# A change to a kernel

A Trainium2 kernel in raw Bass. Each change is traced through the code before it is run; then its result is given, and at the end why.

## The inputs

From the reference program:

~~~python
kernel_name = 'mk_xattn_seq_d1_seqx_r8_e6c2ed'
_drawn_inputs = setup_inputs
def setup_inputs(seed: int=0):
    np.random.seed(seed)
    _w = jnp.asarray
    def _rec_inputs():
        import jax
        import jax.numpy as jnp
        _rk = jax.random.key(seed)
        x = -0.0002928 + 1 * jax.random.normal(jax.random.fold_in(_rk, 1), (16, 100, 128), jnp.float32)
        _lenS = 100 - jax.random.randint(jax.random.fold_in(_rk, 7), (16,), 0, max(1, 100 // 4) + 1, jnp.int32)
        _lenS2 = 1444 - jax.random.randint(jax.random.fold_in(_rk, 8), (16,), 0, max(1, 1444 // 4) + 1, jnp.int32)
        _ctx_1024P = jax.random.normal(jax.random.fold_in(_rk, 11), (16, 16, 128), jnp.float32)
        _ctx_1024c = jax.random.dirichlet(jax.random.fold_in(_rk, 511), 0.3 * jnp.ones((16,), jnp.float32), (16, 1444))
        _ctx_1024t = jnp.einsum('bsk,bkd->bsd', _ctx_1024c, _ctx_1024P)
        _ctx_1024t = _ctx_1024t * jax.lax.rsqrt(jnp.mean(jnp.square(_ctx_1024t)) + 1e-12) * 0.953939
        ctx_1024 = -1.39393e-06 + 0.999914 * (_ctx_1024t + 0.3 * jax.random.normal(jax.random.fold_in(_rk, 611), (16, 1444, 128), jnp.float32))
        return (x, ctx_1024)
    x, ctx_1024 = _rec_inputs()
    def _L0_xattn_setup():
        import jax, jax.numpy as jnp
        import numpy as np
        B, L, D_E = (2, 256, 128)
        H, D_Q = (16, 64)
        EPS = 1e-05
        key = jax.random.key(seed)
        ks = jax.random.split(key, 12)
        s_in = 1.0 / np.sqrt(D_E)
        s_mid = 1.0 / np.sqrt(H * D_Q)
        return {'pre_q': jax.random.normal(ks[0], (B, L, D_E), jnp.float32), 'pre_k': jax.random.normal(ks[1], (B, L, D_E), jnp.float32), 'Wq': jax.random.normal(ks[2], (D_E, H * D_Q), jnp.float32) * s_in, 'bq': jnp.zeros((H * D_Q,), jnp.float32), 'Wk': jax.random.normal(ks[3], (D_E, H * D_Q), jnp.float32) * s_in, 'bk': jnp.zeros((H * D_Q,), jnp.float32), 'Wv': jax.random.normal(ks[4], (D_E, H * D_Q), jnp.float32) * s_in, 'bv': jnp.zeros((H * D_Q,), jnp.float32), 'Wo': jax.random.normal(ks[5], (H * D_Q, D_E), jnp.float32) * s_mid, 'bo': jnp.zeros((D_E,), jnp.float32), 'gamma': jnp.ones((D_E,), jnp.float32), 'beta': jnp.zeros((D_E,), jnp.float32)}
    _L0_xattn_all = _L0_xattn_setup()
    _L0_xattn_in = {k: v for k, v in _L0_xattn_all.items() if k in ('Wq', 'bq', 'Wk', 'bk', 'Wv', 'bv', 'Wo', 'bo', 'gamma', 'beta')}
    del _L0_xattn_all
    return {'x': x, 'ctx_1024': ctx_1024, 'L0_xattn_Wq': _L0_xattn_in['Wq'], 'L0_xattn_bq': _L0_xattn_in['bq'], 'L0_xattn_Wk': _L0_xattn_in['Wk'], 'L0_xattn_bk': _L0_xattn_in['bk'], 'L0_xattn_Wv': _L0_xattn_in['Wv'], 'L0_xattn_bv': _L0_xattn_in['bv'], 'L0_xattn_Wo': _L0_xattn_in['Wo'], 'L0_xattn_bo': _L0_xattn_in['bo'], 'L0_xattn_gamma': _L0_xattn_in['gamma'], 'L0_xattn_beta': _L0_xattn_in['beta']}
def setup_inputs(seed=0):
    import zlib
    import numpy as np
    out = dict(_drawn_inputs(seed))
    spreads = {'L0_xattn_bq': (0.0, 0.417),
     'L0_xattn_bk': (0.0, 0.8),
     'L0_xattn_bv': (0.0, 0.1),
     'L0_xattn_bo': (0.0, 0.1),
     'L0_xattn_gamma': (1.0, 0.2),
     'L0_xattn_beta': (0.0, 0.1)}
    factors = {}
    for name, (base, spread) in spreads.items():
        noise = np.random.default_rng([zlib.crc32(name.encode()), seed]).standard_normal(out[name].shape)
        drawn = base * np.exp(spread * noise) if base else spread * noise
        out[name] = jnp.asarray(drawn.astype(out[name].dtype))
    for name, factor in factors.items():
        out[name] = (out[name] * factor).astype(out[name].dtype)
    return out
~~~

## The kernel

This version passes the check below. Parts that the changes do not touch are left out, as marked.

~~~python
from contextlib import ExitStack
import concourse.bass as bass
from concourse import mybir
ALU = mybir.AluOpType
ACT = mybir.ActivationFunctionType
AX = mybir.AxisListType
F32 = mybir.dt.float32
F16 = mybir.dt.float16
P = 128
HEAD_DIM = 64
EPS = 1e-5
C_RANGE = 2.0 ** 5
# ... lines 13 to 16 left out
def cross_attention_kernel(nc, x, ctx_in, Wq, bq, Wk, bk, Wv, bv, Wo, bo, gamma, beta, out):
    B, QL, D = x.shape
    KL = ctx_in.shape[1]
    H = Wq.shape[1] // HEAD_DIM
    D_H = H * HEAD_DIM
    PAIRS = H // 2
    ROWS = H * QL
    KT = -(-KL // P)
    KTAIL = KL - (KT - 1) * P
    assert 3 * KTAIL <= P and B % 2 == 0
    WHOLE, HALF = divmod(ROWS, P)
    assert HALF == P // 2
    IN_PAIR = 2 * WHOLE + 1
    MIXED = WHOLE
    SEGS = WHOLE + 1
    N = IN_PAIR * (B // 2)
# ... lines 33 to 39 stand in the diff
    HG = 4
    NG = H // HG
    XG = 4
    NX = B // XG
    RING = 8
    P32S = 2
    UNSCALES = 4
    SCALE = float(HEAD_DIM) ** -0.5
    G_AT = 1
# ... lines 49 to 69 left out
    def segments_before(n):
        pair, i = divmod(n, IN_PAIR)
        return 2 * SEGS * pair + i + (1 if i > MIXED else 0)
    def window(n):
        pair, i = divmod(n, IN_PAIR)
        return (2 * pair, i) if i < MIXED else (2 * pair + 1, i - MIXED)
    def halves(n):
        return 16 * (n // 2 + 1)
    with ExitStack() as es:
        def sb(name, shape, dt=F32):
            return es.enter_context(nc.sbuf_tensor(name, shape, dt))
        def sem(name):
            return es.enter_context(nc.semaphore(name))
# ... lines 83 to 90 stand in the diff
        ct_lo = sb("ct_lo", [P, 2, KT * P], F16)
        c_raw = sb("c_raw", [P, 2, KT, D])
        ident = sb("ident", [P, P])
        early_sb = sb("early_sb", [P, 4, PAIRS, P])
        w_t = [early_sb[:, i] for i in range(3)]
        bv_wide = early_sb[:, 3]
        a16 = early_sb[:, 0:2].rearrange("p i c e -> p (i c e)").bitcast(F16).rearrange(
            "p (h i d) -> p h i d", i=2, d=P)
        x16 = early_sb[:, 2:4].rearrange("p i c e -> p (i c e)").bitcast(F16)[:, 0:2 * B * QL].rearrange(
# ... lines 100 to 102 left out
        ax_parts = sb("ax_parts", [P, 2, NG])
        ax_max = sb("ax_max", [P, 2])
        ax_top = sb("ax_top", [P, 2])
        ax_un = sb("ax_un", [P, 2])
        ax_scale = sb("ax_scale", [P, 2])
        g_un = sb("g_un", [P, 1])
        rows_sb = sb("rows_sb", [1, 3, P])
        ones_row = sb("ones_row", [1, P])
        table = sb("table", [P, 1])
        x_sb = sb("x_sb", [QL, B, D])
        xT = sb("xT", [P, B, QL])
        a_sb = sb("a_sb", [P, H, P])
        m_sb = sb("m_sb", [P, H, P])
        gb_sb = sb("gb_sb", [P, H])
        gb_b = sb("gb_b", [P, 2, H])
        g_un_b = sb("g_un_b", [P, 2])
# ... lines 119 to 125 stand in the diff
        g_raw = sb("g_raw", [P, H, QL])
        g_hi = sb("g_hi", [P, 2, ROWS], F16)
        g_lo = sb("g_lo", [P, 2, ROWS], F16)
        p32 = sb("p32", [P, P32S, SCOREW])
        bq_pairs = sb("bq_pairs", [P, PAIRS, 2])
        nmax = sb("nmax", [P, RING])
        psums = sb("psums", [P, RING])
        rsum = sb("rsum", [P, RING])
        rinv = sb("rinv", [P, RING])
# ... lines 135 to 137 left out
        z = sb("z", [QL, 2, D])
# ... lines 139 to 143 left out
        zn = sb("zn", [QL, 2, D])
        zg = sb("zg", [QL, 2, D])
        y = sb("y", [QL, 2, D])
        ps = es.enter_context(nc.psum_tensor("ps", [P, 8, 512], F32))
        O_BANK, JOB_BANK = 6, 7
# ... lines 149 to 155 left out
        s_top = sem("context_max_spread")
        s_axt = sem("ax_max_spread")
        s_ctop = sem("context_max_on_every_partition")
# ... lines 159 to 175 left out
        s_axa = sem("ax_max")
        s_axu = sem("ax_unscale_ready")
        s_axs = sem("ax_scale_ready")
        s_16h = sem("ax_hi_ready")
        s_16s = sem("ax_scaled")
        s_16 = sem("ax_split")
# ... lines 182 to 187 left out
        s_cs = sem("context_scaled")
        s_cl = sem("context_lo_ready")
# ... lines 190 to 205 left out
        s_th = [sem(f"p_hi_transposed{i}") for i in range(2)]
        s_tl = [sem(f"p_lo_transposed{i}") for i in range(2)]
        s_pv = sem("pv_ready")
        s_ot = sem("o_t_ready")
        s_fin = sem("output_projected")
        s_z = sem("residual_added")
        s_st = sem("stats_ready")
        s_ag = sem("mean_var_ready")
        s_vp = sem("var_plus_eps_ready")
        s_rd = sem("rstd_ready")
        s_zn = sem("normed_ready")
        s_zg = sem("gamma_applied")
        s_y = sem("y_ready")
# ... lines 219 to 239 stand in the diff
        def context_landed(b):
            return 16 * LOADS * (b // 2 + 1)
        def emptied(eng, k):
            if k in BY_VECTOR:
                eng.wait_ge(s_evd, BY_VECTOR.index(k) + 1)
            else:
                eng.wait_ge(s_eva, BY_SCALAR.index(k) + 1)
        def split(bank, n, w):
            return bank[:, 0:n * w].rearrange("p (n w) -> p n w", w=w)
        block = es.enter_context(nc.Block())
        @block.sync
        def _(sp):
            def load_context(b, g):
                a, e = TG * g, min(TG * g + TG, KT - 1)
                par = b % 2
                whole = ctx_in[b:b + 1, a * P:e * P, :].rearrange("o (t p) d -> p (o t) d", p=P)
                sp.dma_start(c_raw[:, par, a:e, :], whole).then_inc(s_c[par], 16)
                if g == NT - 1:
                    tail = ctx_in[b:b + 1, (KT - 1) * P:KL, :].rearrange("o p d -> p o d")
                    for i in range(3):
                        sp.dma_start(c_raw[i * KTAIL:(i + 1) * KTAIL, par, KT - 1:KT, :], tail).then_inc(s_c[par], 16)
            for half in range(2):
                cols = slice(half * D_H // 2, (half + 1) * D_H // 2)
                sp.dma_start(w_raw[0][:, cols], Wq[:, cols]).then_inc(s_w[0][half], 16)
            sp.wait_ge(s_zero, 1)
            for g in range(NT):
                load_context(0, g)
            sp.dma_start(x_sb[:, 0:XG, :], x[0:XG, :, :].rearrange("b q d -> q b d")).then_inc(s_x[0], 16)
            for half in range(2):
                cols = slice(half * D_H // 2, (half + 1) * D_H // 2)
                sp.dma_start(w_raw[2][:, cols], Wv[:, cols]).then_inc(s_w[2][half], 16)
            for g in range(NT):
                load_context(1, g)
            sp.dma_start(x_sb[:, XG:B, :], x[XG:B, :, :].rearrange("b q d -> q b d")).then_inc(s_x[1], 16)
            def transpose_context_hi(b):
                par = b % 2
                sp.wait_ge(s_chi, NT * (b + 1))
                if b > 1:
                    sp.wait_ge(s_sc, last_tile(b - 2) + 1)
                sp.dma_start_transpose(ct_hi[:, par, :].rearrange("p (t k) -> p t k", k=P),
                                       c_hi[:, par, :, :].rearrange("p t d -> p (t d)")).then_inc(s_cth[par], 16)
            def transpose_context_lo(b):
                par = b % 2
                if b == 0:
                    sp.wait_ge(s_clf, NT)
                else:
                    sp.wait_ge(s_cl, NT * b)
                if b > 1:
                    sp.wait_ge(s_sc, last_tile(b - 2) + 1)
                sp.dma_start_transpose(ct_lo[:, par, :].rearrange("p (t k) -> p t k", k=P),
                                       c_lo[:, par, :, :].rearrange("p t d -> p (t d)")).then_inc(s_ctl[par], 16)
# ... lines 291 to 306 stand in the diff
            transpose_context_hi(0)
            transpose_context_lo(0)
            for n in range(N + 1):
                if n >= 1:
                    transpose_lo(n - 1)
                if n == N:
                    break
                transpose_hi(n)
                w, r = window(n)
                if LOAD_AT <= r < LOAD_AT + NT and w + 2 < B:
                    if r == LOAD_AT:
                        sp.wait_ge(s_chl, w + 1)
                    load_context(w + 2, r - LOAD_AT)
                if r == CT_HI_AT and w + 1 < B:
                    transpose_context_hi(w + 1)
                if r == CT_LO_AT and w + 1 < B:
                    transpose_context_lo(w + 1)
                if r == STORE_AT and w >= 2:
                    store(w - 2)
            store(B - 2)
            store(B - 1)
            for par in range(2):
                sp.wait_ge(s_out[par], 16 * (B // 2))
# ... lines 330 to 340 stand in the diff
            def project_queries(bank, b, g):
                for c in range(HG):
                    mm = pe.matmul(bank[:, c * QL:(c + 1) * QL], a_sb[:, HG * g + c, :], xT[:, b, :],
                                   start=True, stop=True)
                return mm
            def project_queries_16(bank, b, g):
                for c in range(HG):
                    for a_part, x_part in ((0, 0), (1, 0), (0, 1)):
                        mm = pe.matmul(bank[:, c * QL:(c + 1) * QL], a16[:, HG * g + c, a_part, :], x16[:, b, x_part, :],
                                       start=(a_part + x_part == 0), stop=(x_part == 1))
                return mm
            def project_out(bank, par, heads):
                for h in heads:
                    mm = pe.matmul(bank[0:QL, 0:P], o_t[:, par, h * QL:(h + 1) * QL], m_sb[:, h, :],
                                   start=(h == 0), stop=(h == H - 1), skip_group_check=True)
                return mm
            def transpose_weights(i, half, k):
                bank = take(k)
                pe.wait_ge(s_w[i][half], 16)
                for c in range(4):
                    col = (4 * half + c) * P
                    mm = pe.transpose(bank[:, c * P:(c + 1) * P], w_raw[i][:, col:col + P], ident[:, :])
                mm.then_inc(s_fill, 1)
            def transpose_x(g, k):
                bank = take(k)
                pe.wait_ge(s_x[0 if g == 0 else 1], 16)
                for c in range(XG):
                    mm = pe.transpose(bank[:, c * QL:(c + 1) * QL], x_sb[:, XG * g + c, :], ident[0:QL, 0:QL])
                return mm
            def head_products_by_two(lhs, rhs, g, k):
                even, odd = take(k), take(k + 1)
                for c in range(HG):
                    h = 2 * HG * (g // 2) + 2 * c
# ... lines 374 to 379 left out
            def head_products(lhs, rhs, g, k):
                bank = take(k)
                for c, h in enumerate(range(H)[every_other(g)]):
                    mm = pe.matmul(bank[:, c * P:(c + 1) * P], lhs[half_rows(h), h // 2, :],
                                   rhs[half_rows(h), h // 2, :], start=True, stop=True)
                mm.then_inc(s_fill, 1)
            def query_bias(bank):
                pe.wait_ge(s_bq, 32)
                for c in range(PAIRS):
                    mm = pe.matmul(bank[:, XG * QL + 2 * c:XG * QL + 2 * c + 2], w_t[1][:, c, :], bq_pairs[:, c, :],
                                   start=True, stop=True)
                return mm
            def spread(column):
                return column.to_broadcast([P, P])
            def spread_context_max(bank, b):
                pe.wait_ge(s_cm, b + 1)
                pe.matmul(bank[:, 0:P], spread(c_max[:, NT:NT + 1]), ident[:, :], start=True, stop=True).then_inc(s_top, 1)
# ... lines 397 to 403 stand in the diff
                pe.transpose(ps[:, JOB_BANK, 0:P], ident[:, :], ident[:, :])
            for half in range(2):
                for i in range(2):
                    transpose_weights(i, half, 2 * half + i)
            for k in range(4):
                emptied(pe, k)
            head_products_by_two(w_t[0], w_t[1], 0, J_A)
            query_bias(take(J_X))
            head_products_by_two(w_t[0], w_t[1], 2, J_A + 2)
            transpose_x(0, J_X).then_inc(s_fill, 1)
            spread_context_max(job_bank(J_G + 2), 0)
            for k in (J_A, J_A + 1, J_X):
                emptied(pe, k)
            for g in range(NG):
                if g == 2:
                    emptied(pe, J_A + 2)
                    emptied(pe, J_A + 3)
                    pe.wait_ge(s_ctop, 1)
                project_queries(take(J_G + g), 0, g).then_inc(s_fill, 1)
# ... lines 423 to 433 left out
            def once(k):
                if k in (J_V0, J_V1):
                    transpose_weights(2, 0 if k == J_V0 else 1, k)
                elif k in J_M:
                    if k == J_M0:
                        emptied(pe, J_V0)
                        emptied(pe, J_V1)
                        pe.wait_ge(s_wo, 16)
                    head_products(w_t[2], wo_sb, J_M.index(k), k)
                elif k == J_R:
                    pe.wait_ge(s_gv, 2 * NG)
                    bias_rows(k)
                else:
                    transpose_x(1 + (J_X1, J_X2, J_X3).index(k), k).then_inc(s_fill, 1)
            def scores(n):
                bank = 3 * (n % 2)
                for b, row, rows, at in segments(n):
                    if n == first_tile(b):
                        pe.wait_ge(s_cth[b % 2], 16 * (b // 2 + 1))
                    g = (row + rows - 1) // (HG * QL)
                    if b == 0 and g == 0:
                        pe.wait_ge(s_gf, 1)
                    elif row == 0 or g > (row - 1) // (HG * QL):
                        pe.wait_ge(s_gs, NG * b + g)
# ... lines 458 to 461 left out
                for part in range(3):
                    for k in range(3):
                        a, e = KEYW * k, min(KEYW * k + KEYW, KL)
                        for b, row, rows, at in segments(n):
                            if part == 2 and k == 0 and n == first_tile(b):
                                pe.wait_ge(s_ctl[b % 2], 16 * (b // 2 + 1))
                            g = (g_hi, g_lo, g_hi)[part][:, b % 2, row:row + rows]
                            ct = (ct_hi, ct_hi, ct_lo)[part][:, b % 2, a:e]
                            mm = pe.matmul(ps[at:at + rows, bank + k, 0:e - a], g, ct, start=(part == 0), stop=(part == 2))
                mm.then_inc(s_sc, 1)
            def weigh(n):
                par = n % 2
                for i, (b, row, rows, at) in enumerate(segments(n)):
                    out_t = ps[:, O_BANK, at:at + rows]
                    if n > 0:
                        pe.wait_ge(s_ot, segments_before(n))
                    if n == first_tile(b):
                        pe.wait_ge(s_chl, b + 1)
# ... lines 480 to 491 stand in the diff
                bank = ps[:, JOB_BANK, :]
                for k in ONCE.get(n, ()):
                    once(k)
# ... lines 495 to 516 stand in the diff
                    if g == 0:
                        if w == 1:
                            emptied(pe, J_R)
                            for k in J_M:
                                emptied(pe, k)
                        if b < B:
                            pe.wait_ge(s_gv, NG * b)
                        else:
                            pe.wait_ge(s_z, B - 2)
                        pe.wait_ge(s_ot, SEGS * w)
                    mm = project_out(bank, (w - 1) % 2, range(HG * g, HG * (g + 1)))
                    if g == NG - 1:
                        mm.then_inc(s_fin, 1)
                if r == TOP_AT and w + 2 < B:
# ... lines 531 to 538 stand in the diff
                if n < N:
                    if n == 0:
                        for k in (J_X, J_G, J_G + 1):
                            emptied(pe, k)
                    if n == 1:
                        for k in (J_A + 1, J_G + 2, J_G + 3):
# ... lines 545 to 551 stand in the diff
                    job(n)
                else:
                    if n == N:
                        pe.wait_ge(s_z, B - 1)
                    pe.wait_ge(s_ot, segments_before(n - LAG))
                    project_out(ps[:, JOB_BANK, :], (B - 1) % 2, range(heads_in(n - LAG - 1) if n > N else 0, heads_in(n - LAG)))
            pe.wait_ge(s_ot, SEGS * B)
            project_out(ps[:, JOB_BANK, :], (B - 1) % 2, range(heads_in(N - 1), H)).then_inc(s_fin, 1)
        def empty_prologue(eng, k, s_done, copy, scaled):
            eng.wait_ge(s_fill, k + 1)
            bank = job_bank(k)
            if k < J_A:
                last = copy(w_t[k % 2][:, 4 * (k // 2):4 * (k // 2) + 4, :], split(bank, 4, P))
            elif k < J_X:
                last = scaled(a_sb[:, every_other(k - J_A), :], split(bank, HG, P), SCALE)
            elif k == J_X:
                last = copy(xT[:, 0:XG, :], split(bank, XG, QL))
            elif k in (J_V0, J_V1):
                half = 0 if k == J_V0 else 4
                last = copy(w_t[2][:, half:half + 4, :], split(bank, 4, P))
            elif k == J_R:
                last = copy(rows_b[:, :, :], split(bank, 3, P))
            elif k in J_M:
                last = scaled(m_sb[:, every_other(J_M.index(k)), :], split(bank, HG, P), 1.0 / P_RANGE)
            else:
                g = 1 + (J_X1, J_X2, J_X3).index(k)
                last = copy(xT[:, XG * g:XG * g + XG, :], split(bank, XG, QL))
            last.then_inc(s_done, 1)
        def query_columns(g):
            return slice(HG * QL * g, HG * QL * (g + 1))
        def query_group(g):
            return g_raw[:, HG * g:HG * g + HG, :].rearrange("p h q -> p (h q)")
        @block.vector
        def _(dve):
            scaled = lambda o, i, by: dve.tensor_scalar(o, i, by, None, ALU.mult)
# ... lines 587 to 590 left out
            dve.memset(p_lo[:, :, KL + 2 * KTAIL:KT * P], 0.0)
            dve.memset(ax_parts[:, :, :], 0.0).then_inc(s_axz, 1)
            dve.memset(ones_row[:, :], 1.0).then_inc(s_const, 1)
            def context_max(b, g):
# ... lines 595 to 598 left out
                dve.tensor_reduce(c_max[:, g:g + 1], c_raw[:, b % 2, TG * g:TG * g + TG, :].rearrange("p t d -> p (t d)"),
                                  AX.X, ALU.max, apply_absolute_value=True).then_inc(s_am, 1)
                if g == NT - 1:
                    dve.wait_ge(s_am, NT * b + NT)
                    dve.tensor_reduce(c_max[:, NT:NT + 1], c_max[:, 0:NT], AX.X, ALU.max).then_inc(s_cm, 1)
            def context_scale(b, bank):
                dve.wait_ge(s_top, b + 1)
                dve.tensor_reduce(c_top[:, :], bank[:, 0:P], AX.X, ALU.max).then_inc(s_ctop, 1)
                dve.wait_ge(s_ctop, b + 1)
# ... lines 608 to 612 left out
                dve.tensor_scalar(un, c_top[:, :], C_LEAST, 1.0 / C_RANGE, ALU.max, ALU.mult).then_inc(s_us, 1)
                dve.wait_ge(s_us, b + 1)
                dve.reciprocal(alpha[:, b % 2:b % 2 + 1], un).then_inc(s_al, 1)
            def copy_queries(b, g, bank):
                heads = slice(HG * g, HG * g + HG)
                by = unscale[:, b % UNSCALES:b % UNSCALES + 1] if b < 3 else g_un_b[:, b % 2:b % 2 + 1]
                return dve.scalar_tensor_tensor(
                    out=g_raw[:, heads, :], in0=split(bank, HG, QL), scalar=by,
                    in1=gb_b[:, b % 2, heads].unsqueeze(2).to_broadcast([P, HG, QL]), op0=ALU.mult, op1=ALU.add)
            empty(0)
            empty(2)
            empty(J_A)
            for g in range(NT):
                context_max(0, g)
            context_scale(0, job_bank(J_G + 2))
            for g in range(NT):
                tiles = slice(TG * g, TG * g + TG)
                dve.wait_ge(s_chi, g + 1)
                dve.scalar_tensor_tensor(out=c_lo[:, 0, tiles, :].rearrange("p t d -> p (t d)"),
                                         in0=c_raw[:, 0, tiles, :].rearrange("p t d -> p (t d)"), scalar=alpha[:, 0:1],
                                         in1=c_hi[:, 0, tiles, :].rearrange("p t d -> p (t d)"),
                                         op0=ALU.mult, op1=ALU.subtract).then_inc(s_clf, 1)
            dve.wait_ge(s_gsc, 1)
            for g in range(NG):
                dve.wait_ge(s_fill, J_G + g + 1)
                copy_queries(0, g, job_bank(J_G + g)).then_inc(s_evd, 1)
                if g == 1:
                    dve.memset(ps[:, 2, LASTW:KEYW], NEVER).then_inc(s_never, 1)
# ... lines 641 to 643 left out
            emptied(dve, J_A + 1)
            dve.memset(ps[:, 5, LASTW:KEYW], NEVER).then_inc(s_never, 1)
            def parts_max(g):
                if g < NG:
                    data, result = a_sb[:, HG * g:HG * g + HG, :], ax_parts[:, 0, g:g + 1]
                    if g == 0:
                        for k in range(J_A, J_A + 4):
                            emptied(dve, k)
                else:
                    data, result = x_sb[:, XG * (g - NG):XG * (g - NG) + XG, :], ax_parts[0:QL, 1, g - NG:g - NG + 1]
                    dve.wait_ge(s_x[1], 16)
                dve.wait_ge(s_axz, 1)
                dve.tensor_reduce(result, data.rearrange("p i d -> p (i d)"), AX.X, ALU.max,
                                  apply_absolute_value=True).then_inc(s_ax, 1)
                if g == 2 * NG - 1:
                    dve.wait_ge(s_ax, 2 * NG)
# ... lines 660 to 666 stand in the diff
                dve.tensor_tensor(g_un[:, :], ax_un[:, 0:1], ax_un[:, 1:2], ALU.mult).then_inc(s_axs, 1)
                dve.reciprocal(ax_scale[:, :], ax_un[:, :]).then_inc(s_axs, 1)
            def row_max(n):
                bank = 3 * (n % 2)
                dve.wait_ge(s_sc, n + 1)
                dve.tensor_reduce(nmax[:, n % RING:n % RING + 1], ps[:, bank:bank + 3, 0:KEYW], AX.XY, ALU.max,
                                  negate=True).then_inc(s_nm, 1)
            def row_inverse(n):
                i = n % RING
                dve.wait_ge(s_exp, n + 1)
                dve.tensor_scalar(rsum[:, i:i + 1], psums[:, i:i + 1], 1.0 / P_RANGE, None, ALU.mult).then_inc(s_rs, 1)
                dve.wait_ge(s_rs, n + 1)
                dve.reciprocal(rinv[:, i:i + 1], rsum[:, i:i + 1]).then_inc(s_ri, 1)
            def lo_part(n):
                par, i = n % 2, n % RING
                dve.wait_ge(s_hi, n + 1)
                if n > 1:
                    dve.wait_ge(s_tl[par], halves(n - 2))
                dve.scalar_tensor_tensor(out=p_lo[:, par, 0:KL], in0=p32[:, n % P32S, 0:KL], scalar=rinv[:, i:i + 1],
                                         in1=p_hi[:, par, 0:KL], op0=ALU.mult, op1=ALU.subtract).then_inc(s_lo, 1)
            def take_queries(b, g):
                dve.wait_ge(s_gj, NG * (b - 1) + g + 1)
                dve.wait_ge(s_gsc, b + 1)
                dve.wait_ge(s_gs, NG * (b - 1) + g)
                copy_queries(b, g, ps[:, JOB_BANK, :]).then_inc(s_gv, 1)
            def take_rows(b):
# ... lines 693 to 697 left out
                dve.tensor_tensor(z[:, par, :], ps[0:QL, JOB_BANK, 0:D], x_sb[:, b, :], ALU.add).then_inc(s_z, 1)
# ... lines 699 to 702 left out
            def norm_rows(b):
                par = b % 2
                dve.wait_ge(s_rd, b + 1)
                dve.tensor_scalar(zn[:, par, :], z[:, par, :], mv[:, par, 0:1], rstd[:, par:par + 1], ALU.subtract,
                                  ALU.mult).then_inc(s_zn, 1)
            for n in range(N + 1):
                if n < N:
# ... lines 710 to 712 left out
                if n == N:
# ... lines 714 to 718 left out
                for k in ONCE.get(n, ()):
                    if k in BY_VECTOR:
                        empty(k)
                if n < NT:
                    context_max(1, n)
                elif n == FIRST_TOP:
                    context_scale(1, ps[:, JOB_BANK, :])
                if CMAX_AT <= r < CMAX_AT + NT and w + 2 < B:
                    context_max(w + 2, r - CMAX_AT)
                g = r - (G_AT if w else G_AT_FIRST)
                if 0 <= g < NG and w + 1 < B:
# ... lines 730 to 741 stand in the diff
        def _(act):
            for half in range(2):
                cols = slice(half * D_H // 2, (half + 1) * D_H // 2)
                act.dma_start(w_raw[1][:, cols], Wk[:, cols]).then_inc(s_w[1][half], 16)
            act.wait_ge(s_bqz, 1)
            for i in range(2):
                rows = slice(HEAD_DIM * i, HEAD_DIM * i + HEAD_DIM)
                act.dma_start(bq_pairs[rows, :, i:i + 1], bq.rearrange("(c i p o) -> i p c o", i=2, p=HEAD_DIM, o=1)[i],
                              allow_slow_non_contiguous=True).then_inc(s_bq, 16)
            act.wait_ge(s_ident, 1)
            act.activation(table[:, :], ident[:, 0:1], ACT.Exp)
# ... lines 753 to 755 left out
            def context_hi(b, g):
                if g == 0:
                    act.wait_ge(s_al, b + 1)
                    if b > 1:
                        act.wait_ge(s_pv, SEGS * (b - 1))
                tiles = slice(TG * g, TG * g + TG)
                act.activation(c_hi[:, b % 2, tiles, :], c_raw[:, b % 2, tiles, :], ACT.Copy,
                               scale=alpha[:, b % 2:b % 2 + 1]).then_inc(s_chi, 1)
            for k in (1, 3, J_A + 1, J_A + 2, J_A + 3, J_X):
                empty(k)
            act.activation(gb_sb[:, :], job_bank(J_X)[:, XG * QL:XG * QL + H], ACT.Copy, scale=SCALE).then_inc(s_gb, 1)
            for g in range(NT):
                context_hi(0, g)
            for g in range(NG):
                emptied(act, J_G + g)
                act.copy(g_hi[:, 0, query_columns(g)], query_group(g)).then_inc(s_part, 1)
            def exponentials(n):
# ... lines 773 to 777 left out
                act.activation(p32[:, n % P32S, :].rearrange("p (k w) -> p k w", w=KEYW), ps[:, bank:bank + 3, 0:KEYW],
                               ACT.Exp, bias=nmax[:, i:i + 1], accum_out=psums[:, i:i + 1]).then_inc(s_exp, 1)
            def hi_part(n):
                par, i = n % 2, n % RING
                act.wait_ge(s_ri, n + 1)
                if n > 1:
                    act.wait_ge(s_th[par], halves(n - 2))
                act.activation(p_hi[:, par, 0:KL], p32[:, n % P32S, 0:KL], ACT.Copy, scale=rinv[:, i:i + 1]).then_inc(s_hi, 1)
            def hi_tail(n):
                par, i = n % 2, n % RING
                if n > 1:
                    act.wait_ge(s_tl[par], halves(n - 2))
                tail = p32[:, n % P32S, (KT - 1) * P:KL].unsqueeze(1).to_broadcast([P, 2, KTAIL])
                act.activation(p_lo[:, par, KL:KL + 2 * KTAIL].rearrange("p (i k) -> p i k", i=2), tail, ACT.Copy,
                               scale=rinv[:, i:i + 1]).then_inc(s_pt, 1)
            def take_result(n):
                for i, (b, row, rows, at) in enumerate(segments(n)):
                    act.wait_ge(s_pv, segments_before(n) + len(segments(n)))
                    if row == 0 and b > 1:
                        act.wait_ge(s_fin, b - 1)
                    act.activation(o_t[:, b % 2, row:row + rows], ps[:, O_BANK, at:at + rows], ACT.Copy,
                                   scale=unscale[:, b % UNSCALES:b % UNSCALES + 1]).then_inc(s_ot, 1)
            for n in range(N + LAG):
                if n < N:
# ... lines 802 to 812 stand in the diff
                for k in ONCE.get(n, ()):
                    if k in BY_SCALAR:
                        empty(k)
                if A16_AT <= n < A16_AT + NG:
                    g = n - A16_AT
                    act.wait_ge(s_axs, 2)
                    act.activation(a16[:, HG * g:HG * g + HG, 0, :], a_sb[:, HG * g:HG * g + HG, :], ACT.Copy,
                                   scale=ax_scale[:, 0:1]).then_inc(s_16h, 1)
                elif X16_AT <= n < X16_AT + NX:
                    g = n - X16_AT
                    if g == 0:
                        for k in range(J_V0, N_PRO):
                            emptied(act, k)
                    act.activation(x16[:, XG * g:XG * g + XG, 0, :], xT[:, XG * g:XG * g + XG, :], ACT.Copy,
                                   scale=ax_scale[:, 1:2]).then_inc(s_16h, 1)
        @block.gpsimd
        def _(pool):
            pool.memset(ident[:, :], 0.0).then_inc(s_id0, 1)
            pool.wait_ge(s_id0, 1)
            pool.affine_select(out=ident[:, :], in_=ident[:, :], compare_op=ALU.not_equal, fill=1.0, base=0,
                               pattern=[[-1, P]], channel_multiplier=1).then_inc(s_ident, 1)
            pool.memset(c_raw[:, :, KT - 1, :], 0.0).then_inc(s_zero, 1)
# ... lines 835 to 839 left out
            def query_scales(b):
                un = unscale[:, b % UNSCALES:b % UNSCALES + 1]
                pool.wait_ge(s_al, b + 1)
                if b > 1:
                    pool.wait_ge(s_gv, NG * (b - 2))
                if b > 2:
                    pool.wait_ge(s_axs, 2)
                    pool.tensor_scalar(g_un_b[:, b % 2:b % 2 + 1], g_un[:, :], un, 1.0, ALU.mult, ALU.mult)
                pool.tensor_scalar(gb_b[:, b % 2, :], gb_sb[:, :], un, 1.0, ALU.mult, ALU.mult).then_inc(s_gsc, 1)
            def split_queries(b, g):
                par, cols = b % 2, query_columns(g)
                pool.wait_ge(s_gv, NG * (b - 1) + g + 1)
# ... lines 852 to 854 left out
                pool.wait_ge(s_part, NG * b + g + 1)
                pool.tensor_tensor(g_lo[:, par, cols], query_group(g), g_hi[:, par, cols], ALU.subtract).then_inc(s_gs, 1)
            def context_tail(b):
                par = b % 2
                if b > 1:
                    pool.wait_ge(s_pv, SEGS * (b - 1))
                pool.tensor_copy(c_tail[:, par, :], c_lo[:, par, KT - 1, :]).then_inc(s_tail, 1)
                pool.wait_ge(s_tail, b + 1)
                pool.tensor_copy(c_tail[0:2 * KTAIL, par, :], c_hi[0:2 * KTAIL, par, KT - 1, :]).then_inc(s_chl, 1)
# ... lines 864 to 877 stand in the diff
            def inverse_deviation(b):
                par = b % 2
                pool.wait_ge(s_ag, b + 1)
                pool.tensor_scalar(vpe[:, par:par + 1], mv[:, par, 1:2], EPS, None, ALU.add).then_inc(s_vp, 1)
                pool.wait_ge(s_vp, b + 1)
                pool.tensor_tensor(rstd[:, par:par + 1], vpe[:, par:par + 1], mhalf[:, :], ALU.pow).then_inc(s_rd, 1)
            def scale_rows(b):
                par = b % 2
                pool.wait_ge(s_zn, b + 1)
                pool.tensor_tensor(zg[:, par, :], zn[:, par, :], rows_b[0:QL, 1, :], ALU.mult).then_inc(s_zg, 1)
# ... lines 888 to 891 left out
            def leave_lo(i, raw, parts, scale):
                n, w = raw.shape[1], raw.shape[2]
                at = c_scaled[:, 0:n * w].rearrange("p (n w) -> p n w", w=w)
                if i:
                    pool.wait_ge(s_16, i)
                pool.tensor_scalar(at, raw, scale, 1.0, ALU.mult, ALU.mult).then_inc(s_16s, 1)
                pool.wait_ge(s_16s, i + 1)
                pool.tensor_tensor(parts[:, :, 1, :], at, parts[:, :, 0, :], ALU.subtract).then_inc(s_16, 1)
            pool.wait_ge(s_gb, 1)
            query_scales(0)
            for g in range(1, NG):
# ... lines 903 to 905 left out
            pool.wait_ge(s_clf, NT)
            context_tail(0)
            pool.wait_ge(s_bvl, 16)
            pool.tensor_copy(bv_wide[:, :, :],
                             bv_sb[:, :].unsqueeze(2).to_broadcast([P, PAIRS, P])).then_inc(s_bvw, 1)
            for w in range(B):
                b = w + 1
                if b < B:
                    query_scales(b)
# ... lines 915 to 925 stand in the diff
                        emptied(pool, J_X3)
# ... lines 927 to 937 stand in the diff
            inverse_deviation(B - 1)
            scale_rows(B - 1)
_INS = ['x', 'ctx_1024', 'L0_xattn_Wq', 'L0_xattn_bq', 'L0_xattn_Wk', 'L0_xattn_bk', 'L0_xattn_Wv', 'L0_xattn_bv',
        'L0_xattn_Wo', 'L0_xattn_bo', 'L0_xattn_gamma', 'L0_xattn_beta']
_OUTS = [((16, 100, 128), 'float32')]
def kernel(**inputs):
    import numpy as _np
    import concourse.bacc as _bacc
# ... lines 946 to 960 left out
~~~

## The check

Each version is built for the chip and then run in the instruction-level simulator with its race detector on. The run must end, and the outputs must be finite and agree with the reference within bounds. A version can fail by a data race, a semaphore race, a deadlock, NaN or inf, wrong values, a read of memory that it has not written, or a refusal by the build. The simulator fills memory that was never written with NaN and refuses most reads of bytes that still belong to an earlier tile. The race detector takes semaphore waits and drains, with what follows from them, as order. Queue order serves between TensorE's matmuls and transposes, except in the row-tile case below; on another engine it does not order a compute instruction's write after an earlier compute instruction's read, whatever the distance. It also counts as data races, when nothing orders them, two engines on one PSUM bank and 32-partition quadrant, reads included; two matmuls from different row tiles of one tiling mode into one bank and quadrant; and two Pool instructions in which different Q7 cores both read or both write the same 16 partitions, the cores being counted from each operand's start partition. A wait on an engine's compute instruction covers its earlier compute instructions. Most reads of SBUF or PSUM bytes last written under another tensor's name are refused, padding included.

## Change 1, to the kernel above

~~~diff
--- before.py
+++ after.py
@@ -33,7 +33,8 @@
     KEYW = 482
     LASTW = KL - 2 * KEYW
     SCOREW = 3 * KEYW
-    LAG = 3
+    LAG = 4
+    PTS = 3
     LOADS = 6
     TG = 4
     NT = KT // TG
@@ -83,8 +84,8 @@
         sb("pad_to_256_bytes", [P, 32])
         p_hi = sb("p_hi", [P, 2, KT * P], F16)
         p_lo = sb("p_lo", [P, 2, KT * P], F16)
-        pt_hi = sb("pt_hi", [P, 2, KT - 1, P], F16)
-        pt_lo = sb("pt_lo", [P, 2, KT, P], F16)
+        pt_hi = sb("pt_hi", [P, PTS, KT - 1, P], F16)
+        pt_lo = sb("pt_lo", [P, PTS, KT, P], F16)
         c_hi = sb("c_hi", [P, 2, KT, D], F16)
         c_lo = sb("c_lo", [P, 2, KT, D], F16)
         ct_hi = sb("ct_hi", [P, 2, KT * P], F16)
@@ -119,7 +120,7 @@
         rows_b = sb("rows_b", [P, 3, P])
         c_tail = sb("c_tail", [P, 2, D], F16)
         c_max = sb("c_max", [P, NT + 1])
-        c_scaled = sb("c_scaled", [P, KT * D])
+        c_scaled = sb("c_scaled", [P, TG * D])
         c_top = sb("c_top", [P, 1])
         alpha = sb("alpha", [P, 2])
         unscale = sb("unscale", [P, UNSCALES])
@@ -219,21 +220,22 @@
         s_out = [sem(f"stored{i}") for i in range(2)]
         J_A, J_X = 4, 8
         J_G = 9
-        J_V0, J_X1, J_V1, J_X2, J_M0, J_X3 = range(J_G + NG, J_G + NG + 6)
-        J_M1, J_M2, J_M3, J_R = range(J_X3 + 1, J_X3 + 5)
+        J_V0, J_X1, J_V1, J_X2, J_X3 = range(J_G + NG, J_G + NG + 5)
+        J_M0, J_M1, J_M2, J_M3, J_R = range(J_X3 + 1, J_X3 + 6)
         N_PRO = J_R + 1
         J_M = (J_M0, J_M1, J_M2, J_M3)
-        BY_SCALAR = [1, 3, J_A + 1, J_A + 2, J_A + 3, J_X, J_V0, J_X1, J_V1, J_M0, J_M1, J_M3]
+        BY_SCALAR = [1, 3, J_A + 1, J_A + 2, J_A + 3, J_X, J_V0, J_X1, J_V1, J_M1, J_M3]
         BY_VECTOR = [k for k in range(N_PRO) if k not in BY_SCALAR]
-        ONCE = {0: (J_V0, J_X1), 1: (J_V1, J_X2), 2: (J_M0, J_X3), 8: (J_M1,), 9: (J_M2,), 10: (J_M3,), 17: (J_R,)}
+        ONCE = {0: (J_V0, J_X1), 1: (J_V1, J_X2), 2: (J_X3,),
+                8: (J_M0,), 9: (J_M1,), 10: (J_M2,), 12: (J_M3,), 17: (J_R,)}
         FIRST_TOP = 3
         PARTS_AT = 3
-        AX_AT = 12
-        A16_AT = 13
+        AX_AT = 11
+        A16_AT = 12
         X16_AT = 18
         WARM_UP = 12
         def job_bank(k):
-            return ps[:, k % 8 if k < J_V0 else O_BANK if k in (J_V0, J_V1, J_M0) else JOB_BANK, :]
+            return ps[:, k % 8 if k < J_V0 else O_BANK if k in (J_V0, J_V1) else JOB_BANK, :]
         def every_other(g):
             first = g // 2 * 2 * HG + g % 2
             return slice(first, first + 2 * HG - 1, 2)
@@ -291,16 +293,16 @@
             def transpose_hi(n):
                 par = n % 2
                 sp.wait_ge(s_hi, n + 1)
-                if n > 1:
-                    sp.wait_ge(s_pv, segments_before(n - 1))
-                sp.dma_start_transpose(pt_hi[:, par, :, :], p_hi[:, par, 0:(KT - 1) * P]).then_inc(s_th[par], 16)
+                if n >= PTS:
+                    sp.wait_ge(s_pv, segments_before(n - PTS + 1))
+                sp.dma_start_transpose(pt_hi[:, n % PTS, :, :], p_hi[:, par, 0:(KT - 1) * P]).then_inc(s_th[par], 16)
             def transpose_lo(n):
                 par = n % 2
                 sp.wait_ge(s_lo, n + 1)
                 sp.wait_ge(s_pt, n + 1)
-                if n > 1:
-                    sp.wait_ge(s_pv, segments_before(n - 1))
-                sp.dma_start_transpose(pt_lo[:, par, :, :], p_lo[:, par, :]).then_inc(s_tl[par], 16)
+                if n >= PTS:
+                    sp.wait_ge(s_pv, segments_before(n - PTS + 1))
+                sp.dma_start_transpose(pt_lo[:, n % PTS, :, :], p_lo[:, par, :]).then_inc(s_tl[par], 16)
             def store(b):
                 sp.wait_ge(s_y, b + 1)
                 sp.dma_start(out[b, :, :], y[:, b % 2, :]).then_inc(s_out[b % 2], 16)
@@ -330,11 +332,13 @@
         @block.tensor
         def _(pe):
             def take(k):
-                if k == J_M1:
+                if k == J_M0:
                     pe.wait_ge(s_gv, NG)
+                elif k == J_M3:
+                    pe.wait_ge(s_axa, 1)
                 elif k >= 8:
-                    emptied(pe, {J_V0: J_A + 2, J_X1: J_A + 3, J_V1: J_V0, J_X2: J_X1, J_M0: J_V1, J_X3: J_X2,
-                                 J_M2: J_M1, J_M3: J_M2, J_R: J_M3}.get(k, k - 8))
+                    emptied(pe, {J_V0: J_A + 2, J_X1: J_A + 3, J_V1: J_V0, J_X2: J_X1, J_X3: J_X2,
+                                 J_M1: J_M0, J_M2: J_M1, J_R: J_M3}.get(k, k - 8))
                 return job_bank(k)
             def half_rows(h):
                 return slice(HEAD_DIM * (h % 2), HEAD_DIM * (h % 2) + HEAD_DIM)
@@ -397,7 +401,7 @@
             def spread_ax_max(bank):
                 pe.wait_ge(s_axc, 1)
                 for i in range(2):
-                    mm = pe.matmul(bank[:, i * P:(i + 1) * P], spread(ax_max[:, i:i + 1]), ident[:, :], start=True, stop=True)
+                    mm = pe.matmul(bank[:, (1 + i) * P:(2 + i) * P], spread(ax_max[:, i:i + 1]), ident[:, :], start=True, stop=True)
                 mm.then_inc(s_axt, 1)
             pe.wait_ge(s_ident, 1)
             for _ in range(WARM_UP):
@@ -480,12 +484,12 @@
                     pe.wait_ge(s_th[par], halves(n))
                     for t in range(KT - 1):
                         for c in (c_hi, c_lo):
-                            pe.matmul(out_t, c[:, b % 2, t, :], pt_hi[:, par, t, at:at + rows],
+                            pe.matmul(out_t, c[:, b % 2, t, :], pt_hi[:, n % PTS, t, at:at + rows],
                                       start=(t == 0 and c is c_hi), stop=False)
                     pe.wait_ge(s_tl[par], halves(n))
                     for t in range(KT):
                         c = c_hi[:, b % 2, t, :] if t < KT - 1 else c_tail[:, b % 2, :]
-                        mm = pe.matmul(out_t, c, pt_lo[:, par, t, at:at + rows], start=False, stop=(t == KT - 1))
+                        mm = pe.matmul(out_t, c, pt_lo[:, n % PTS, t, at:at + rows], start=False, stop=(t == KT - 1))
                     mm.then_inc(s_pv, 1)
             def job(n):
                 w, r = window(n)
@@ -495,22 +499,19 @@
                 if n == FIRST_TOP:
                     emptied(pe, J_X3)
                     spread_context_max(bank, 1)
-                if n == AX_AT:
-                    pe.wait_ge(s_ctop, 3)
-                    spread_ax_max(bank)
                 b, g = w + 1, r - (G_AT if w else G_AT_FIRST)
                 if 0 <= g < NG and b < B:
                     if g > 0:
                         pe.wait_ge(s_gv, NG * (b - 1) + g)
                     elif b == 2:
-                        pe.wait_ge(s_axu, 1)
+                        emptied(pe, J_M3)
                     else:
                         pe.wait_ge(s_ctop, b + 1)
                     if b < 3:
                         project_queries(bank, b, g).then_inc(s_gj, 1)
                     else:
                         if b == 3 and g == 0:
-                            pe.wait_ge(s_16, 4)
+                            pe.wait_ge(s_16, NG + NX)
                         project_queries_16(bank, b, g).then_inc(s_gj, 1)
                 g = r - FIN_AT
                 if 0 <= g < NG and w > 0:
@@ -531,8 +532,10 @@
                     if w > 0:
                         pe.wait_ge(s_z, w)
                     else:
-                        emptied(pe, J_M3)
+                        emptied(pe, J_M2)
                     spread_context_max(bank, w + 2)
+                    if n == AX_AT:
+                        spread_ax_max(bank)
             def heads_in(n):
                 return (HALF + P * (n - first_tile(B - 1) - 1)) // QL
             for n in range(N + LAG):
@@ -545,7 +548,7 @@
                             emptied(pe, k)
                     scores(n)
                 if n == LAG:
-                    emptied(pe, J_M0)
+                    emptied(pe, J_V1)
                 if n >= LAG:
                     weigh(n - LAG)
                 if n < N:
@@ -660,7 +663,7 @@
                     dve.tensor_reduce(ax_max[:, :], ax_parts[:, :, :], AX.X, ALU.max).then_inc(s_axc, 1)
             def parts_scale():
                 dve.wait_ge(s_axt, 1)
-                dve.tensor_reduce(ax_top[:, :], split(ps[:, JOB_BANK, :], 2, P), AX.X, ALU.max).then_inc(s_axa, 1)
+                dve.tensor_reduce(ax_top[:, :], split(ps[:, JOB_BANK, P:], 2, P), AX.X, ALU.max).then_inc(s_axa, 1)
                 dve.wait_ge(s_axa, 1)
                 dve.tensor_scalar(ax_un[:, :], ax_top[:, :], C_LEAST, 1.0 / AX_RANGE, ALU.max, ALU.mult).then_inc(s_axu, 1)
                 dve.wait_ge(s_axu, 1)
@@ -730,12 +733,12 @@
                     take_queries(w + 1, g)
                 if PARTS_AT <= n < PARTS_AT + 2 * NG:
                     parts_max(n - PARTS_AT)
-                elif n == AX_AT:
-                    parts_scale()
                 if r == TOP_AT and w > 0:
                     norm_rows(w - 1)
                 if r == TOP_AT and w + 2 < B:
                     context_scale(w + 2, ps[:, JOB_BANK, :])
+                if n == AX_AT:
+                    parts_scale()
             take_rows(B - 1)
             norm_rows(B - 1)
         @block.scalar
@@ -802,11 +805,10 @@
                     exponentials(n)
                 if n >= LAG:
                     take_result(n - LAG)
-                if 1 <= n <= N:
-                    hi_tail(n - 1)
                 if n >= N:
                     continue
                 hi_part(n)
+                hi_tail(n)
                 w, r = window(n)
                 if CHI_AT <= r < CHI_AT + NT and w + 1 < B:
                     context_hi(w + 1, r - CHI_AT)
@@ -864,14 +866,15 @@
             def context_lo(b):
                 par = b % 2
                 pool.wait_ge(s_al, b + 1)
-                pool.tensor_scalar(c_scaled[:, :], c_raw[:, par, :, :].rearrange("p t d -> p (t d)"),
-                                   alpha[:, par:par + 1], 1.0, ALU.mult, ALU.mult).then_inc(s_cs, 1)
-                pool.wait_ge(s_cs, b)
                 for g in range(NT):
                     tiles = slice(TG * g, TG * g + TG)
+                    if NT * b + g > NT:
+                        pool.wait_ge(s_cl, NT * (b - 1) + g)
+                    pool.tensor_scalar(c_scaled[:, :], c_raw[:, par, tiles, :].rearrange("p t d -> p (t d)"),
+                                       alpha[:, par:par + 1], 1.0, ALU.mult, ALU.mult).then_inc(s_cs, 1)
+                    pool.wait_ge(s_cs, NT * (b - 1) + g + 1)
                     pool.wait_ge(s_chi, NT * b + g + 1)
-                    pool.tensor_tensor(c_lo[:, par, tiles, :].rearrange("p t d -> p (t d)"),
-                                       c_scaled[:, TG * D * g:TG * D * (g + 1)],
+                    pool.tensor_tensor(c_lo[:, par, tiles, :].rearrange("p t d -> p (t d)"), c_scaled[:, :],
                                        c_hi[:, par, tiles, :].rearrange("p t d -> p (t d)"), ALU.subtract).then_inc(s_cl, 1)
                 pool.wait_ge(s_cl, NT * b)
                 context_tail(b)
@@ -915,11 +918,11 @@
                     for g in range(NG):
                         split_queries(b, g)
                     if w == 1:
-                        pool.wait_ge(s_16h, NG)
-                        for i in range(2):
-                            heads = slice(i * H // 2, (i + 1) * H // 2)
-                            leave_lo(i, a_sb[:, heads, :], a16[:, heads], ax_scale[:, 0:1])
-                        pool.wait_ge(s_16, 2)
+                        for g in range(NG):
+                            pool.wait_ge(s_16h, g + 1)
+                            heads = slice(HG * g, HG * g + HG)
+                            leave_lo(g, a_sb[:, heads, :], a16[:, heads], ax_scale[:, 0:1])
+                        pool.wait_ge(s_16, NG)
                     context_lo(b)
                     if w == 1:
                         emptied(pool, J_R)
@@ -927,11 +930,11 @@
                         pool.wait_ge(s_ax, 2 * NG)
                         pool.tensor_tensor(x_sb[:, :, :], x_sb[:, :, :], rows_b[0:QL, 0:1, :].to_broadcast([QL, B, D]),
                                            ALU.add).then_inc(s_xres, 1)
-                        pool.wait_ge(s_16h, NG + NX)
-                        for i in range(2):
-                            batches = slice(i * B // 2, (i + 1) * B // 2)
-                            leave_lo(2 + i, xT[:, batches, :], x16[:, batches], ax_scale[:, 1:2])
-                        pool.wait_ge(s_16, 4)
+                        for g in range(NX):
+                            pool.wait_ge(s_16h, NG + g + 1)
+                            batches = slice(XG * g, XG * g + XG)
+                            leave_lo(NG + g, xT[:, batches, :], x16[:, batches], ax_scale[:, 1:2])
+                        pool.wait_ge(s_16, NG + NX)
                 if w > 0:
                     inverse_deviation(w - 1)
                     scale_rows(w - 1)
~~~

### Trace

**Step 1. The hunks, in order.**
- Constants: LAG 3→4, new PTS=3.
- `pt_hi`, `pt_lo`: slots 2→3. `c_scaled`: KT*D→TG*D columns.
- J numbering: J_X3=17, J_M0..J_M3=18..21, J_R=22. BY_SCALAR, ONCE, AX_AT 12→11, A16_AT 13→12 and `job_bank` change; J_M0 moves to JOB_BANK.
- SP transposes: slot `n % PTS`, waits on `s_pv`.
- `take`: J_M0 waits `s_gv`, J_M3 waits `s_axa`.
- `spread_ax_max`: columns 128:384 of its bank.
- `weigh`: slot `n % PTS`.
- `job`: the AX block with `s_ctop` 3 goes; `spread_ax_max` follows `spread_context_max`; b=2 waits J_M3; `s_16` 4→8; TOP waits J_M2.
- Start of `weigh`: J_V1 instead of J_M0.
- DVE: `parts_scale` reads columns 128:384, after `context_scale`.
- ACT: `hi_tail(n)` directly after `hi_part(n)`.
- Pool: `context_lo` by groups; `leave_lo` in 4+4 pieces.

**Step 2. Sizes.** QL=100, KL=1444, KT=12, KTAIL=36, WHOLE=12, IN_PAIR=25, N=200, SEGS=13, NT=3, NG=NX=4. `pt_hi` grows by 11·128·2=2816 B, `pt_lo` by 3072 B, and `c_scaled` shrinks by 4096 B, so the net is +1792 B. Names are left out, so no total can be formed; the growth is small. Slot strides of 2816 and 3072 B are multiples of 32.

**Step 3. The three transpose slots.** Does transpose n overwrite a slot still read? Slot n%3 last held tile n−3. `sp.wait_ge(s_pv, segments_before(n - PTS + 1))` is segments_before(n−2), which counts all segments through tile n−3. For n=3 that is segments_before(1)=1, tile 0 done. For n=199 it is all through tile 196. The p_hi and p_lo sources keep two slots, guarded by `halves(n - 2)`. `weigh` reads `n % PTS`, the same slot. Closed.

**Step 4. LAG 4 and waiting cycles.** ACT at trip n waits for transpose n−2, which needs weigh(n−5), in PE trip n−1; that needs take_result(n−6), in ACT trip n−2. No cycle there. The values of CHI_AT, FIN_AT and TOP_AT are left out, so their distance from the later weigh cannot be checked. At the end, n=200: segments_before(196)=204 and heads_in(196)=1088//100=10; the next stops are 12, 13, 14 heads, then `range(heads_in(N - 1), H)` does 14 and 15. All heads are covered once.

**Step 5. `hi_tail` earlier.** It reads p32 and rinv of tile n; `hi_part(n)` on the same queue has waited `s_ri`, which rests on `s_exp`. Its write to p_lo waits `s_tl` for n−2. Tile 199 is now done at n=199, before the `continue` trips. Moving the reads earlier leaves every later wait that covered them still covering them.

**Step 6. Prologue numbering.** DVE empties 0, 2, 4, 9–12, 16, 17, 18, 20, 22; ACT empties 1, 3, 5–8, 13, 14, 15, 19, 21. ONCE issues 13,14 / 15,16 / 17 / 18 / 19 / 20 / 21 / 22 in rising order, so `s_fill` k+1 and both list indices agree. J_M0 at n=8 takes JOB_BANK after `s_gv` 4, the last copy of batch 1's queries. J_V1 is now the last O_BANK user, and weigh(0) waits for it.

**Step 7. `c_scaled` reuse on Pool.** Context b=1: g=0 has no earlier user; g=1 waits `s_cl` 1, g=2 waits 2, and the end waits 3. leave_lo(0) follows that wait. leave_lo(1..3) wait `s_16` 1..3, then the loop waits 4. Context b=2, g=0 waits `s_cl` 3, and `s_cs` reaches 3·1+0+1=4, after the 3 of b=1. Its end waits 6 before leave_lo(4). Widths are 4·128=512 and 4·100=400 columns, within 512. `s_16h` rises only from ACT, so g+1 names one group.

**Step 8. The a16 and x16 overlays.** a16 covers w_t[0] and w_t[1], whose readers end in the prologue; `s_axs` follows parts_max, which waits J_A..J_A+3. J_M3 at n=12 reads w_t[2], outside a16. x16 at n=18 waits J_V0 through J_R. Closed.

**Step 9. Bank 7 at n=11.** n=11 is window (0, 11); the AX call sits inside the TOP test, so it needs TOP_AT=11. TOP_AT itself is left out, but if it differed the AX call would never be issued. PE issues:
`spread_context_max(bank, w + 2)`, whose matmul into columns 0:128 raises `s_top` to 3, then `spread_ax_max(bank)`, which waits only `pe.wait_ge(s_axc, 1)` and writes columns 128:384 of the same bank 7, all 128 partitions.

DVE runs `context_scale(2, ...)`: `dve.wait_ge(s_top, b + 1)`, that is 3, then the reduce over `bank[:, 0:P]`, raising `s_ctop`. Is this read ordered with the two ax matmuls? `s_axc` comes from parts_max(7) at n=10, earlier on the DVE queue than the reduce, so it says nothing about it. The reduce needs only the first matmul; the ax matmuls raise `s_axt`, which DVE awaits later, in `parts_scale`. The removed `pe.wait_ge(s_ctop, 3)` was the line that put the ax matmuls after the read. `emptied(pe, J_M2)` lies before both spreads.

So a PE write and a DVE read of bank 7, in the same quadrants, have no order. The Trainium skill's PSUM page says any two engines on one bank and 32-partition quadrant collide, disjoint columns included. Separating the columns saves the values only.

**Step 10. The rest of bank 7.** `parts_scale` reads 128:384 after `s_axt`; J_M3 writes after `s_axa`, which also covers the earlier reduce on DVE; batch 2's queries wait `emptied(pe, J_M3)`. These hold.

**Step 11. Weighing.** The transpose slots, `c_scaled` and the numbering hold. The unordered pair in step 9 is independent of timing for a detector that takes, between two engines, only waits and drains, with what follows from them, as order, and it comes at n=11. An unseen constant making a deadlock is possible but unsupported. The forecast is a PSUM bank conflict between `spread_ax_max` and `context_scale(2)`.

Verdict before the run: it fails with a data race (chance of passing: 5 in 100).

### Result

The version failed with a data race.

~~~text
PsumBankConflict: PSUM bank conflict (core 0): DVE READ(ps) and the earlier PE WRITE(ps) both use PSUM bank 7, partitions 0-31, and nothing orders them: the earlier instruction is PE instruction #505 and engine DVE is only synchronized with PE instructions through #503.
Prior Instruction I-2295 :  PE Matmult out=[dt.float32@ps_set+3840:[[4096, 128], [1, 128]]] in=[dt.float32@ident_set:[[128, 128], [1, 128]], dt.float32@ax_max_set+1:[[2, 128], [0, 128]]] start_tensor_calc=True stop_tensor_calc=True tile_size=(128, 128) tile_position=(0, 0)  update:S[ax_max_spread]++1
Current Instruction I-13026 : DVE TensorReduce wait:S[context_max_spread]>=3 out=[dt.float32@c_top_set:[[1, 128], [1, 1]]] in=[dt.float32@ps_set+3584:[[4096, 128], [1, 128]]] op=AluOpType.max axis=AxisListType.X  update:S[context_max_on_every_partition]++1
~~~

## Trying a fix

Step 9 found this fault. PE #505 writes at 3840 = 3584+256, the second `spread_ax_max` matmul; DVE reads at 3584 in `context_scale(2)`, and its `context_max_spread` wait reaches only #503. The pair needs an order; issuing `spread_ax_max` first lets that same wait cover all three matmuls.

~~~diff
--- before.py
+++ after.py
@@ -534,7 +534,7 @@
                     else:
                         emptied(pe, J_M2)
-                    spread_context_max(bank, w + 2)
                     if n == AX_AT:
                         spread_ax_max(bank)
+                    spread_context_max(bank, w + 2)
             def heads_in(n):
                 return (HALF + P * (n - first_tile(B - 1) - 1)) // QL
~~~

The increment to `s_top` 3 now comes after both ax matmuls, so the wait in `context_scale(2)` covers every spread write before either DVE read. `s_axc` comes from DVE trip 10 and needs nothing of PE trip 11, so no cycle arises; the counts stay equal and the columns are disjoint. `J_M3` still waits `s_axa`. The remaining risk is a hidden fault from LAG 4 or the earlier `hi_tail`, whose guards are partly left out. Chance of passing: 87 in 100.

The patched version passed the check.

The run confirms the order and the kernel's values in the check; the patched version was not run on a chip. The patch cures the fault by issue order alone and adds no wait. The reduce in `context_scale(2)` now comes after both ax matmuls as well; `s_axc`, for which they wait, is raised by an earlier instruction of the same DVE queue. The other hunks passed only together, so none is proven alone.

## Why change 1 failed

The deciding rule, in the check and on the Trainium skill's PSUM page, is that two engines on one bank and 32-partition quadrant conflict, disjoint columns included. Before the change, `pe.wait_ge(s_ctop, 3)` protected these lines.

On a chip. The fault is real there too: the page measured a TensorE write against a VectorE read as `PSUM_COLLISION`, with readers mostly getting wrong data. This kernel was not run on a chip.

The trace in hindsight. The forecast was right, and step 9 decided it. One phrase there is false: "Separating the columns saves the values only". On the chip the values are not safe, since colliding reads mostly return wrong data, at disjoint columns too, by the PSUM page. Recounted and holding: +1792 B, segments_before(196)=204, heads_in(196)=10 (likely, as its `first_tile` is left out), J_R=22. The doubt over the left-out TOP_AT is settled: the message shows the ax matmul issued beside the reduce that waits for `s_top` at 3. The patched version shows that the slot, lag and `c_scaled` changes hold in the check.

To carry over. When two spreads into one PSUM bank are merged under a single reader's wait, check that the reader's wait covers the last of those matmuls, or that the matmuls it does not cover wait for the reader; separate columns within the same quadrants do not replace that order.
